# A change to a kernel

A Trainium2 kernel in Tile for eight cores. Each change is traced through the code before it is run; then its result is given, and at the end why.

## The inputs

From the reference program:

~~~python
kernel_name = 'mk_conv_seq_d2_conv_nchw192_r2_9e36c9'
~~~

The reference program's inputs, by name, type and shape, before any split over the cores:

~~~text
x: bfloat16 [8, 96, 64, 64]
L0_conv_plk_filter: bfloat16 [96, 1, 17, 17]
L0_conv_bn1_gamma: bfloat16 [96]
L0_conv_bn1_beta: bfloat16 [96]
L0_conv_bn1_mean: bfloat16 [96]
L0_conv_bn1_var: bfloat16 [96]
L0_conv_pw_weight: bfloat16 [96, 96]
L0_conv_bn2_gamma: bfloat16 [96]
L0_conv_bn2_beta: bfloat16 [96]
L0_conv_bn2_mean: bfloat16 [96]
L0_conv_bn2_var: bfloat16 [96]
L0_conv_se_w1: bfloat16 [32, 96]
L0_conv_se_b1: bfloat16 [32]
L0_conv_se_w2: bfloat16 [96, 32]
L0_conv_se_b2: bfloat16 [96]
L0_conv_gamma: bfloat16 [1]
L1_conv_ln_g: bfloat16 [96]
L1_conv_ln_b: bfloat16 [96]
L1_conv_W_in: bfloat16 [96, 384]
L1_conv_conv_w: bfloat16 [192, 4]
L1_conv_conv_b: bfloat16 [192]
L1_conv_W_xproj: bfloat16 [192, 38]
L1_conv_W_dt: bfloat16 [6, 192]
L1_conv_b_dt: bfloat16 [192]
L1_conv_A_log: bfloat16 [192, 16]
L1_conv_D: bfloat16 [192]
L1_conv_W_out: bfloat16 [192, 96]
~~~

## The kernel

This version passes the check below. Lines that stand in the diff are not repeated here, as marked.

~~~python
import numpy as np
import concourse.bass as bass
import concourse.tile as tile
from concourse import mybir
from concourse.kernels.custom_comms.mesh import (
    tile_mesh_allgather_device,
    tile_mesh_alltoall_device,
)
F32 = mybir.dt.float32
BF = mybir.dt.bfloat16
AF = mybir.ActivationFunctionType
ALU = mybir.AluOpType
GROUPS = [list(range(8))]
ALL = ("core_a", "core_b", "hbm")
def input_shard_spec():
    return {
        "L0_conv_plk_filter": (ALL, None, None, None),
        "L0_conv_bn1_gamma": (ALL,),
        "L0_conv_bn1_beta": (ALL,),
        "L0_conv_bn1_mean": (ALL,),
        "L0_conv_bn1_var": (ALL,),
    }
def rev(ap):
    a = [list(d) for d in ap.ap]
    st, n = a[-1]
    return bass.AP(ap.tensor, ap.offset + st * (n - 1), a[:-1] + [[-st, n]])
def raw(t, off, dims):
    a = t[:]
    return bass.AP(a.tensor, a.offset + off, dims)
def kernel(tc: tile.TileContext, ins: dict, outs: list) -> None:
    nc = tc.nc
    out = outs[0]
    pid = nc.partition_id()
    eye = np.eye(128, dtype=np.float32)
    flip = eye[::-1]
    cmat = np.zeros((128, 96), np.float32)
    cmat[0:96] = 96.0 * eye[0:96, 0:96] - 1.0
    consts = nc.inline_tensor(np.concatenate([eye, flip, np.tile(eye[:, 0:12], (1, 8)), cmat], 1), name="k_consts")
    x = ins["x"]
    g = lambda k: ins[k]
    KB = 1024
    with (
        tc.sbuf_pool(name="persist", bufs=1) as pp,
        tc.sbuf_pool(name="ov", bufs=1) as ov,
        tc.psum_pool(name="pg", bufs=1) as pg,
        tc.tile_pool(name="dram", bufs=1, space=bass.MemoryType.DRAM) as dp,
    ):
        O_D = (0, 16384)
        O_CR = 32768
        O_DA = 57344
        O_HH = O_DA + 5 * 4096
        O_HC = O_HH + 6144
        O_YB = O_HC + 6144
        O_MINE = O_YB + 4096
        O_TT = O_MINE + 2048
        O_DT = O_TT + 12288
        O_DTX = O_DT + 12288
# ... lines 58 to 63 stand in the diff
        bn1p = pp.tile([12, 4], BF, name="bn1p")
        for j, k in enumerate(("gamma", "beta", "mean", "var")):
            nc.gpsimd.dma_start(bn1p[:, j : j + 1], raw(g("L0_conv_bn1_" + k), 0, [[1, 12], [1, 1]]))
        cst = pp.tile([128, 448], F32, name="cst")
        nc.gpsimd.dma_start(cst[:], consts[:, :])
        cb = pp.tile([128, 352], BF, name="cb")
        ident = cb[:, 0:128]
        flipb = cb[:, 128:256]
        eps = pp.tile([96, 1], F32, name="eps")
        nc.vector.memset(eps[:], 1e-5)
        u = [pp.tile([128, 4096], BF, name=f"u{t}") for t in range(3)]
        z = [pp.tile([128, 4096], BF, name=f"z{t}") for t in range(2)]
        A = [pp.tile([128, 16], F32, name=f"A{t}") for t in range(2)]
        st = [pp.tile([128, 16], F32, name=f"st{t}") for t in range(3)]
        diagD = [pp.tile([128, 128], BF, name=f"diagD{t}") for t in range(2)]
        Wo = [pp.tile([128, 96], BF, name=f"Wo{t}") for t in range(3)]
        Fd = dp.tile([12 * 1152 + 128], BF, name="Fd")
        Cd = [dp.tile([16, 4096], BF, name=f"Cd{d}") for d in range(2)]
        Dd = [dp.tile([8 * 128 * 1024], BF, name=f"Dd{d}") for d in range(2)]
        def colload(dst, src, n, eng=None):
            (eng or nc.gpsimd).dma_start(dst, raw(src, 0, [[1, n], [1, 1]]))
        def bn_fold(p, name, n):
            s = pp.tile([n, 2], F32, name=name)
            r = pp.tile([n, 1], F32, name=name + "r")
            nc.scalar.activation(r[:], p[:, 3:4], AF.Ln, bias=eps[0:n, 0:1])
            nc.scalar.activation(r[:], r[:], AF.Exp, scale=-0.5)
            nc.vector.tensor_tensor(s[:, 0:1], p[:, 0:1], r[:], ALU.mult)
            nc.vector.tensor_tensor(r[:], p[:, 2:3], s[:, 0:1], ALU.mult)
            nc.vector.tensor_tensor(s[:, 1:2], p[:, 1:2], r[:], ALU.subtract)
            return s
        def nat(ap, jj):
            k, h = jj // 2, jj % 2
            return ap[:, k * 1024 : k * 1024 + 1024].rearrange("p (j h l) -> p h j l", h=2, l=64)[:, h]
        tri = (0, 1, 0)
        flip_flop = [0]
        def evac(o, i):
            flip_flop[0] ^= 1
            if flip_flop[0]:
                return nc.vector.tensor_copy(o, i)
            return nc.scalar.copy(o, i)
        def bank():
            return pg.tile([128, 512], F32, name="bank", bufs=8, offset=0)
        T = ov.tile([128, 108, 2, 64], BF, name="T", offset=0)
        xc = ov.tile([96, 4096], BF, name="xc", offset=27648)
        xbn = ov.tile([96, 4096], BF, name="xbn", offset=35840)
        xin = ov.tile([128, 12, 40, 8], BF, name="xin", offset=44032)
        Fs = ov.tile([12, 18, 64], BF, name="Fs", offset=51712)
        fl = ov.tile([12, 17, 17], BF, name="fl", offset=54016)
        zpad = ov.tile([12, 128], BF, name="zpad", offset=54656)
        ftail = ov.tile([12, 8], BF, name="ftail", offset=54912)
        send = ov.tile([128, 8, 12, 32], BF, name="send", offset=O_DA)
        recv = ov.tile([128, 8, 12, 32], BF, name="recv", offset=O_TT)
# ... lines 116 to 122 stand in the diff
        nc.vector.memset(Fs[:], 0.0)
        nc.sync.dma_start(raw(Fd, 12 * 1152, [[128, 1], [1, 128]]), zpad[0:1, :])
        with tc.high_priority():
            nc.vector.tensor_copy(Fs[:, 1:18, 55:64], fl[:, :, 0:9])
            nc.vector.tensor_copy(Fs[:].rearrange("c a b -> c (a b)")[:, 128:1152].rearrange("c (a b) -> c a b", b=64)[:, :, 0:8], fl[:, 0:16, 9:17])
            nc.vector.tensor_copy(ftail[:], fl[:, 16, 9:17])
            nc.sync.dma_start(raw(Fd, 0, [[1152, 12], [1, 1152]]), Fs[:].rearrange("c a b -> c (a b)"))
            nc.sync.dma_start(raw(Fd, 1152, [[1152, 12], [1, 8]]), ftail[:])
        for q in range(4):
            for b in range(2):
                lastT = nc.sync.dma_start(
                    T[b * 64 : b * 64 + 64, q * 27 : q * 27 + 27, :, :].rearrange("p m a w -> p (m a w)"),
                    raw(Fd, b * 64 + q * 27 * 128, [[1, 64], [1, 27 * 128]]),
                )
            for b in range(2):
                for e in range(2):
                    p0 = b * 64 + e * 32
                    nc.vector.memset(T[p0 : p0 + 32, q * 27 : q * 27 + 27, :, e * 56 : e * 56 + 8], 0.0)
        nc.vector.tensor_copy(cb[:, 0:256], cst[:, 0:256])
        nc.vector.tensor_copy(cb[:, 256:352], cst[:, 352:448])
        bn1f = bn_fold(bn1p, "bn1f", 12)
        ps = bank()
        nc.tensor.matmul(ps[0:96, 0:2], cst[0:12, 256:352], bn1f[:], start=True, stop=True)
        bn1s = pp.tile([96, 2], F32, name="bn1s")
        nc.vector.tensor_copy(bn1s[:], ps[0:96, 0:2])
        nc.vector.memset(xin[:, :, 0:4, :], 0.0)
        nc.vector.memset(xin[:, :, 36:40, :], 0.0)
        for h in range(4):
            sl = slice(h * 1024, h * 1024 + 1024)
            nc.vector.tensor_scalar(xbn[:, sl], xc[:, sl], bn1s[:, 0:1], bn1s[:, 1:2], ALU.mult, ALU.add)
        for i4 in range(8):
            ps = bank()
            for ii in range(4):
                i = i4 * 4 + ii
                nc.tensor.matmul(
                    ps[:, ii * 96 : ii * 96 + 96], xbn[:, i * 128 : i * 128 + 128], cb[0:96, 0:96], start=True, stop=True
                )
            evac(
                xin[:, :, 4 + i4 * 4 : 8 + i4 * 4, :].rearrange("p c i n -> p i c n"),
                ps[:, 0:384].rearrange("p (i n c) -> p i c n", c=12, n=8),
            )
        bn2p = pp.tile([96, 4], BF, name="bn2p")
        for j, k in enumerate(("gamma", "beta", "mean", "var")):
            colload(bn2p[:, j : j + 1], g("L0_conv_bn2_" + k), 96)
        bn2s = bn_fold(bn2p, "bn2s", 96)
        for c in range(12):
            ps = bank()
            for m in range(9):
                nc.tensor.matmul(
                    ps[:, 0:256],
                    T[:, c * 9 + m, :, :].rearrange("p a w -> p (a w)"),
                    xin[:, c, m : m + 32, :].rearrange("p i n -> p (i n)"),
                    start=(m == 0),
                    stop=(m == 8),
                )
            evac(
                send[:, :, c, :].rearrange("p n i -> p i n"),
                ps[:, 0:256].rearrange("p (i n) -> p i n", n=8),
            )
            if c in (5, 11):
                cs0, cs1 = {5: (0, 6), 11: (6, 12)}[c]
                tile_mesh_alltoall_device(
                    tc,
                    recv[:, :, cs0:cs1, :].rearrange("p r c i -> p r (c i)"),
                    send[:, :, cs0:cs1, :].rearrange("p r c i -> p r (c i)"),
# ... lines 188 to 198 stand in the diff
        nc.gpsimd.dma_start(misc[:, 2:3], raw(g("L0_conv_gamma"), 0, [[0, 96], [1, 1]]))
# ... lines 200 to 208 stand in the diff
            colload(vec[0][:, j : j + 1], g(k), 128)
            for r in range(2):
                nc.gpsimd.dma_start(vec[1][r * 64 : r * 64 + 64, j : j + 1], raw(g(k), 128, [[1, 64], [1, 1]]))
        al = [pp.tile([128, 16], BF, name=f"al{t}") for t in range(2)]
        nc.gpsimd.dma_start(al[0][:], raw(g("L1_conv_A_log"), 0, [[16, 128], [1, 16]]))
        Wxl = [pp.tile([128, 38], BF, name=f"Wxl{t}") for t in range(2)]
        nc.gpsimd.dma_start(Wxl[0][:], raw(g("L1_conv_W_xproj"), 0, [[38, 128], [1, 38]]))
        nc.gpsimd.dma_start(Wo[0][:], raw(g("L1_conv_W_out"), 0, [[96, 128], [1, 96]]))
        for r in range(2):
            sl = slice(r * 64, r * 64 + 64)
            nc.gpsimd.dma_start(al[1][sl, :], raw(g("L1_conv_A_log"), 128 * 16, [[16, 64], [1, 16]]))
# ... lines 220 to 233 stand in the diff
        pwl = pp.tile([96, 96], BF, name="pwl")
        nc.gpsimd.dma_start(pwl[:], g("L0_conv_pw_weight")[:, :])
        w1l = pp.tile([32, 96], BF, name="w1l")
        nc.gpsimd.dma_start(w1l[:], g("L0_conv_se_w1")[:, :])
# ... lines 238 to 274 stand in the diff
        ps = bank()
        nc.tensor.matmul(ps[0:96, 0:96], pwl[:], cb[0:96, 0:96], start=True, stop=True)
        nc.tensor.matmul(ps[0:96, 128:160], w1l[:], cb[0:32, 0:32], start=True, stop=True)
        nc.tensor.matmul(ps[0:32, 256:352], w2l[:], cb[0:96, 0:96], start=True, stop=True)
        nc.vector.tensor_copy(pwT[:], ps[0:96, 0:96])
# ... lines 280 to 299 stand in the diff
                hg[:, i4 * 512 : i4 * 512 + 512],
                ps[0:96, :],
                AF.Gelu,
                bias=bn2s[:, 1:2],
# ... lines 304 to 309 stand in the diff
        nc.vector.tensor_scalar_mul(pmb[:], pm[:], 1.0 / 4096)
        ps = bank()
        nc.tensor.matmul(ps[0:32, 0:1], w1T[:], pmb[:], start=True, stop=True)
        a1 = pp.tile([32, 1], BF, name="a1")
        nc.scalar.activation(a1[:], ps[0:32, 0:1], AF.Relu, bias=miscf[0:32, 0:1])
        ps = bank()
        nc.tensor.matmul(ps[0:96, 0:1], w2T[:], a1[:], start=True, stop=True)
        ag = pp.tile([96, 1], F32, name="ag")
        nc.scalar.activation(ag[:], ps[0:96, 0:1], AF.Tanh, bias=miscf[:, 1:2], scale=0.5)
        nc.vector.tensor_scalar(ag[:], ag[:], 1.0, miscf[:, 2:3], ALU.add, ALU.mult)
# ... lines 320 to 357 stand in the diff
                for k in range(4):
                    nc.tensor.matmul(
                        ps[po : po + dn, :],
                        Wc[:, k, d0 : d0 + dn],
                        src[:, 1 + k + j * 512 : 1 + k + j * 512 + 512],
                        start=(k == 0),
                        stop=(k == 3),
                    )
        def z_mm(ps, zi, j):
            if zi == 0:
                nc.tensor.matmul(ps[:], Win[:, 192:320], xnf[:, 4 + j * 512 : 516 + j * 512], start=True, stop=True)
            else:
                for src, po in ((xnf, 0), (xnb, 64)):
                    nc.tensor.matmul(
                        ps[po : po + 64, :], Win[:, 320:384], src[:, 4 + j * 512 : 516 + j * 512], start=True, stop=True
                    )
        def blk(ap):
            return ap.rearrange("p (j l) -> p j l", l=64)
        def cnat(ap, h):
            return ap.rearrange("p (j h l) -> p h j l", h=2, l=64)[:, h]
        class Chunk:
            pass
        def chunk_tiles(k):
# ... lines 381 to 387 stand in the diff
        def xproj_mm(ps, k, h):
            for t in range(3):
                nc.tensor.matmul(ps[:], Wx2[:, t, :], nat(u[t], 2 * k + h), start=(t == 0), stop=(t == 2))
        def bt_mm(ps, k):
            for j in range(8):
                for t in range(3):
                    nc.tensor.matmul(
                        ps[:, j * 32 : j * 32 + 32],
                        u[t][:, (k * 8 + j) * 128 : (k * 8 + j) * 128 + 128],
                        WxB[:, t, :],
                        start=(t == 0),
                        stop=(t == 2),
                    )
        def diag_write(c, d):
            for h in range(2):
                nc.sync.dma_start(
                    raw(Dd[d], h * 64 * 1024, [[1040, 64], [128 * 1024, 8], [1, 16]]), c.BT[h * 64 : h * 64 + 64, :, d, :]
                )
        def c_write(c, k):
            for d in range(2):
                nc.sync.dma_start(Cd[d][:, k * 1024 : k * 1024 + 1024], c.dtr[64 * d + 6 : 64 * d + 22, :])
        def dt_mm(ps, c, t, h):
            nc.tensor.matmul(ps[:], WdF[:, t, :], c.dtr[:, h * 512 : h * 512 + 512], start=True, stop=True)
        def dtx_mul(c, k, t, h):
# ... lines 412 to 424 stand in the diff
            nc.sync.dma_start(
                Dt[:].rearrange("p j l s -> p j (l s)"), raw(Dd[d], 0, [[1024, 128], [128 * 1024, 8], [1, 1024]])
            )
            Dcur[d, k] = Dt
# ... lines 429 to 489 stand in the diff
                    mm(ps)
                    old = list(pend)
                    pend.clear()
                    pend.append(lambda: ev(ps))
# ... lines 494 to 513 stand in the diff
            def silu():
                flush()
                for t in range(3):
                    sl = u[t][:, k * 1024 : k * 1024 + 1024]
                    nc.scalar.activation(sl, sl, AF.Silu)
                for zi, kk in zl:
                    sl = z[zi][:, kk * 1024 : kk * 1024 + 1024]
                    nc.scalar.activation(sl, sl, AF.Silu)
                nc.scalar.preload_act_table_set("natural_log_exp_and_others")
            slots.append(silu)
            pair(lambda ps: bt_mm(ps, k), lambda ps: nc.scalar.copy(c.BT[:].rearrange("p a d s -> p (a d s)"), ps[:, 0:256]))
            for h in range(2):
                pair(lambda ps, h=h: xproj_mm(ps, k, h), lambda ps, h=h: nc.scalar.copy(c.dtr[:, h * 512 : h * 512 + 512], ps[:]))
            def wr():
                flush()
                diag_write(c, 0)
# ... lines 530 to 550 stand in the diff
            b0 = 4096 - n0 - 512
            ps = pg.tile([96, 512], F32, name="bgb", bufs=2, offset=12288)
            nc.tensor.matmul(ps[:], Wo[0][:], u[0][:, n0 : n0 + 512], start=True, stop=False)
            nc.tensor.matmul(ps[:], Wo[1][:], u[1][:, n0 : n0 + 512], start=False, stop=False)
            nc.tensor.matmul(ps[:], Wo[2][:], rev(u[1][:, b0 : b0 + 512]), start=False, stop=False)
            nc.tensor.matmul(ps[:], Wo[0][:], rev(u[2][:, b0 : b0 + 512]), start=False, stop=True)
            mine = ov.tile([96, 512], BF, name="mine", bufs=2, offset=O_MINE)
            nc.scalar.copy(mine[:], ps[:])
            every = ov.tile([96, 8, 512], BF, name="every", bufs=2, offset=O_XN)
            tile_mesh_allgather_device(tc, every[:], mine[:], "R p f -> S p R f", replica_groups=GROUPS)
            nc.sync.dma_start(out[:, :, :, :].rearrange("b c h w -> c b (h w)")[:, :, n0 : n0 + 512], every[:])
        units = []
        for k in range(4):
            for t in range(3):
                for h0, nh in ((0, 1), (1, 1)) if (k == 3 and t == 2) else ((0, 2),):
                    for s in range(16):
                        units.append((k, t, s, h0, nh))
        NU = len(units)
        dAs, bs, hs_, Crs, yp = {}, {}, {}, {}, {}
        def emit_exp(n):
            k, t, s, h0, nh = units[n]
            dA = ov.tile([128, 1024], F32, name="dA", bufs=5, offset=O_DA)
            nc.scalar.activation(
                dA[:, 0 : nh * 512], C[k].dt[t][:, h0 * 512 : (h0 + nh) * 512], AF.Exp, scale=A[tri[t]][:, s : s + 1]
            )
            dAs[n] = dA
# ... lines 577 to 582 stand in the diff
                for j in range(8):
# ... lines 584 to 590 stand in the diff
                            ds = slice(d * 64, d * 64 + 64)
                            nc.tensor.matmul(
                                bps[ds, i, ocol], C[k].dtxT[hs, j, 1, ds], Dcur[d, k][hs, j, :, s], start=True, stop=True
                            )
            bs[n] = bps
            if k < 3 and s == 15:
                if t == 1:
                    d_load(k + 1, 0)
                if t == 2:
                    d_load(k + 1, 1)
        def emit_cload(n):
            k, t, s, h0, nh = units[n]
            if s % 4:
                return
            w = nh * 512
            c0 = k * 1024 + h0 * 512
            Cr = ov.tile([128, 4, 1024], BF, name="Cr", bufs=3, offset=O_CR)
            for d, lo, n_ in (((t // 2, 0, 128),) if t != 1 else ((0, 0, 64), (1, 64, 64))):
                nc.sync.dma_start(Cr[lo : lo + n_, :, 0:w], raw(Cd[d], s * 4096 + c0, [[0, n_], [4096, 4], [1, w]]))
            for i in range(4):
                Crs[n + i] = Cr
        def emit_scan(n):
            k, t, s, h0, nh = units[n]
            w = nh * 512
            hh = ov.tile([128, 1024], BF, name="hh", bufs=3, offset=O_HH)
            nc.vector.tensor_tensor_scan(
                hh[:, 0:w],
                dAs.pop(n)[:, 0:w],
                bs.pop(n)[:].rearrange("p a b -> p (a b)")[:, 0:w],
                0.0 if k == 0 else st[t][:, s : s + 1],
                ALU.mult,
                ALU.add,
            )
            hs_[n] = hh
        def emit_state(n):
            k, t, s, h0, nh = units[n]
            if k < 3 or (nh == 1 and h0 == 0):
                nc.scalar.copy(st[t][:, s : s + 1], hs_[n][:, nh * 512 - 1 : nh * 512])
        def emit_c(n):
            k, t, s, h0, nh = units[n]
            w = nh * 512
            if s == 0 and h0 == 0:
                yp[k, t] = pg.tile([128, 2, 512], F32, name="yps", offset=8192)
            hC = ov.tile([128, 1024], BF, name="hC", bufs=3, offset=O_HC)
            nc.gpsimd.tensor_tensor(hC[:, 0:w], hs_[n][:, 0:w], Crs[n][:, s % 4, 0:w], ALU.mult)
            for i in range(nh):
                nc.tensor.matmul(
                    yp[k, t][:, h0 + i, :], ident, hC[:, i * 512 : i * 512 + 512], start=(s == 0 and h0 == 0), stop=(s == 15 and h0 == 1)
                )
        def finish(n):
            k, t, s, h0, nh = units[n]
            if s != 15:
                return
            yps = yp[k, t]
            c0 = k * 1024 + h0 * 512
            w = nh * 512
            if h0 == 0:
                for h in range(2):
                    nc.tensor.matmul(yps[:, h, :], diagD[tri[t]][:], nat(u[t], 2 * k + h), start=(h >= nh), stop=(h < nh))
            zz = z[tri[t]][:, c0 : c0 + w] if t < 2 else rev(z[0][:, 4096 - c0 - w : 4096 - c0])
            yb = ov.tile([128, 1024], BF, name="yb", bufs=2, offset=O_YB)
            nc.scalar.copy(yb[:, 0:w], yps[:].rearrange("p a b -> p (a b)")[:, h0 * 512 : h0 * 512 + w])
# ... lines 653 to 659 stand in the diff
        bg = []
        cnt = 0
        for n in range(NU):
            k, t, s, h0, nh = units[n]
            if t == 0 and s == 0:
                bg = background(k + 1) if k < 3 else []
                cnt = 0
            emit_cload(n)
            if n + LE < NU:
                emit_exp(n + LE)
            if n + 1 < NU:
                emit_b(n + 1)
            emit_scan(n)
            if n >= 1:
                emit_state(n - 1)
# ... lines 675 to 682 stand in the diff
~~~

## The check

Each version is built for the chip and then run in the instruction-level simulator with its race detector on. The run must end, and the outputs must be finite and agree with the reference within bounds. A version can fail by a data race, a semaphore race, a deadlock, NaN or inf, wrong values, a read of memory that it has not written, or a refusal by the build. The simulator fills memory that was never written with NaN and refuses most reads of bytes that still belong to an earlier tile. Tile gives a tile its slot at its first write; tiles of one tag take their slots in the order in which the code first writes them, while other ready work may be reordered; a deadlock over slots is found when the kernel is built.

## Change 1, to the kernel above

~~~diff
--- before.py
+++ after.py
@@ -58,6 +58,7 @@
         O_DTR = O_DTX + 6144
         O_BT = O_DTR + 4096
         O_XN = O_BT + 1024
+        O_X = O_XN + 16448
         msched = tc.manual_schedule(engines={mybir.EngineType.Activation})
         msched.__enter__()
         nc.scalar.preload_act_table_set("natural_log_exp_and_others")
@@ -116,7 +117,7 @@
         zt = ov.tile([128, 1024], BF, name="zt", offset=O_DTR)
         nc.sync.dma_start(fl[:], g("L0_conv_plk_filter")[:, :, :, :].rearrange("c o h w -> c (o h) w"))
         for n in range(8):
-            (nc.scalar, nc.sync)[n % 2].dma_start(
+            nc.scalar.dma_start(
                 xc[n * 12 : n * 12 + 12, :], x[n, bass.ds(pid * 12, 12), :, :].rearrange("c h w -> c (h w)")
             )
         nc.vector.memset(zpad[:], 0.0)
@@ -188,11 +189,11 @@
                     replica_groups=GROUPS,
                 )
         ones = pp.tile([96, 96], BF, name="ones")
-        nc.gpsimd.memset(ones[:], 1.0)
+        nc.vector.memset(ones[:], 1.0)
         eps96 = pp.tile([96, 1], F32, name="eps96")
-        nc.gpsimd.memset(eps96[:], 96.0 * 96.0 * 1e-5)
-        nc.gpsimd.memset(Wo[1][:], 0.0)
-        nc.gpsimd.memset(Wo[2][:], 0.0)
+        nc.vector.memset(eps96[:], 96.0 * 96.0 * 1e-5)
+        nc.vector.memset(Wo[1][:], 0.0)
+        nc.vector.memset(Wo[2][:], 0.0)
         misc = pp.tile([96, 5], BF, name="misc")
         colload(misc[0:32, 0:1], g("L0_conv_se_b1"), 32)
         colload(misc[:, 1:2], g("L0_conv_se_b2"), 96)
@@ -200,9 +201,9 @@
         colload(misc[:, 3:4], g("L1_conv_ln_g"), 96)
         colload(misc[:, 4:5], g("L1_conv_ln_b"), 96)
         miscf = pp.tile([96, 5], F32, name="miscf")
-        nc.gpsimd.tensor_copy(miscf[0:32, 0:1], misc[0:32, 0:1])
-        nc.gpsimd.tensor_copy(miscf[:, 1:5], misc[:, 1:5])
-        nc.gpsimd.tensor_scalar_mul(miscf[:, 1:3], miscf[:, 1:3], 0.5)
+        nc.vector.tensor_copy(miscf[0:32, 0:1], misc[0:32, 0:1])
+        nc.vector.tensor_copy(miscf[:, 1:5], misc[:, 1:5])
+        nc.vector.tensor_scalar_mul(miscf[:, 1:3], miscf[:, 1:3], 0.5)
         vec = [pp.tile([128, 3], BF, name=f"vec{t}") for t in range(2)]
         vecf = [pp.tile([128, 3], F32, name=f"vecf{t}") for t in range(2)]
         for j, k in enumerate(("L1_conv_conv_b", "L1_conv_b_dt", "L1_conv_D")):
@@ -220,14 +221,14 @@
             nc.gpsimd.dma_start(Wxl[1][sl, :], raw(g("L1_conv_W_xproj"), 128 * 38, [[38, 64], [1, 38]]))
             nc.gpsimd.dma_start(Wo[1 + r][sl, :], raw(g("L1_conv_W_out"), 128 * 96, [[96, 64], [1, 96]]))
         WdF = pp.tile([128, 3, 128], BF, name="WdF")
-        nc.gpsimd.memset(WdF[:], 0.0)
+        nc.vector.memset(WdF[:], 0.0)
         wd = g("L1_conv_W_dt")
         nc.gpsimd.dma_start(WdF[0:6, 0, :], wd[:, 0:128])
         nc.gpsimd.dma_start(WdF[64:70, 2, :], wd[:, 0:128])
         nc.gpsimd.dma_start(WdF[0:6, 1, 0:64], wd[:, 128:192])
         nc.gpsimd.dma_start(WdF[64:70, 1, 64:128], wd[:, 128:192])
         Win = pp.tile([128, 384], BF, name="Win")
-        nc.gpsimd.memset(Win[96:128, :], 0.0)
+        nc.vector.memset(Win[96:128, :], 0.0)
         nc.gpsimd.dma_start(Win[0:96, :], g("L1_conv_W_in")[:, :])
         cw = pp.tile([96, 768], BF, name="cw")
         nc.gpsimd.dma_start(cw[:], raw(g("L1_conv_conv_w"), 0, [[0, 96], [1, 768]]))
@@ -238,37 +239,39 @@
         w2l = pp.tile([96, 32], BF, name="w2l")
         nc.gpsimd.dma_start(w2l[:], g("L0_conv_se_w2")[:, :])
         Wc = pp.tile([128, 4, 192], BF, name="Wc")
-        nc.gpsimd.memset(Wc[96:128, :, :], 0.0)
+        nc.vector.memset(Wc[96:128, :, :], 0.0)
         cwv = cw[:].rearrange("p (d k) -> p k d", k=4)
         for k in range(4):
-            nc.gpsimd.tensor_tensor(Wc[0:96, k, :], Win[0:96, 0:192], cwv[:, k, :], ALU.mult)
+            nc.vector.tensor_tensor(Wc[0:96, k, :], Win[0:96, 0:192], cwv[:, k, :], ALU.mult)
         Wx2 = pp.tile([128, 3, 128], BF, name="Wx2")
         WxB = pp.tile([128, 3, 32], BF, name="WxB")
-        nc.gpsimd.memset(Wx2[:], 0.0)
-        nc.gpsimd.memset(WxB[:], 0.0)
+        nc.vector.memset(Wx2[:], 0.0)
+        nc.vector.memset(WxB[:], 0.0)
         for rows, t, wl, c, cB in (
             (slice(0, 128), 0, 0, 0, 0),
             (slice(0, 128), 2, 0, 64, 16),
             (slice(0, 64), 1, 1, 0, 0),
             (slice(64, 128), 1, 1, 64, 16),
         ):
-            nc.gpsimd.tensor_copy(Wx2[rows, t, c : c + 6], Wxl[wl][rows, 0:6])
-            nc.gpsimd.tensor_copy(Wx2[rows, t, c + 6 : c + 22], Wxl[wl][rows, 22:38])
-            nc.gpsimd.tensor_copy(WxB[rows, t, cB : cB + 16], Wxl[wl][rows, 6:22])
+            nc.vector.tensor_copy(Wx2[rows, t, c : c + 6], Wxl[wl][rows, 0:6])
+            nc.vector.tensor_copy(Wx2[rows, t, c + 6 : c + 22], Wxl[wl][rows, 22:38])
+            nc.vector.tensor_copy(WxB[rows, t, cB : cB + 16], Wxl[wl][rows, 6:22])
         for t in range(2):
-            nc.gpsimd.tensor_copy(vecf[t][:], vec[t][:])
-            nc.gpsimd.tensor_scalar_mul(diagD[t][:], ident, vecf[t][:, 2:3])
+            nc.vector.tensor_copy(vecf[t][:], vec[t][:])
+            nc.vector.tensor_scalar_mul(diagD[t][:], ident, vecf[t][:, 2:3])
+        msk = pp.tile([128, 64], BF, name="msk")
+        nc.vector.tensor_tensor(msk[:], ident[:, 0:64], ident[:, 64:128], ALU.add)
         xnf = ov.tile([128, 4100], BF, name="xnf", offset=O_XN)
         xnb = ov.tile([128, 4100], BF, name="xnb", offset=O_XN + 8224)
         for xn in (xnf, xnb):
-            nc.gpsimd.memset(xn[96:128, :], 0.0)
-            nc.gpsimd.memset(xn[0:96, 0:4], 0.0)
-        xr = ov.tile([96, 4096], BF, name="xr", offset=O_DA + 8192)
+            nc.vector.memset(xn[96:128, :], 0.0)
+            nc.vector.memset(xn[0:96, 0:4], 0.0)
+        xr = ov.tile([96, 4096], BF, name="xr", offset=O_X)
         with tc.issue_after(lastT.ins):
             nc.sync.dma_start(xr[:], x[bass.ds(pid, 1), :, :, :].rearrange("a c h w -> (a c) (h w)"))
         nc.scalar.preload_act_table(AF.Gelu)
         h1 = ov.tile([96, 4096], BF, name="h1", offset=0)
-        hg = ov.tile([96, 4096], BF, name="hg", offset=O_DA)
+        hg = ov.tile([96, 4096], BF, name="hg", offset=O_D[1])
         pwT = pp.tile([96, 96], BF, name="pwT")
         w1T = pp.tile([96, 32], BF, name="w1T")
         w2T = pp.tile([32, 96], BF, name="w2T")
@@ -280,20 +283,16 @@
         nc.vector.tensor_copy(w1T[:], ps[0:96, 128:160])
         nc.vector.tensor_copy(w2T[:], ps[0:32, 256:352])
         acc = pp.tile([96, 8], F32, name="acc")
-        for i4 in range(8):
+        msched.__exit__(None, None, None)
+        msched = tc.manual_schedule(engines={mybir.EngineType.Activation, mybir.EngineType.PE})
+        msched.__enter__()
+        def h1_part(i4):
             ps = bank()
             for ii in range(4):
                 i = i4 * 4 + ii
                 nc.tensor.matmul(ps[0:96, ii * 128 : ii * 128 + 128], recv[:, :, :, i].rearrange("p r c -> p (r c)"), flipb, start=True, stop=True)
-            first = nc.vector.tensor_copy(h1[:, i4 * 512 : i4 * 512 + 512], ps[0:96, :])
-            if i4 == 1:
-                with tc.issue_after(first.ins):
-                    nc.vector.memset(zt[:], 0.0)
-                for d in range(2):
-                    for e in range(2):
-                        nc.sync.dma_start(
-                            raw(Dd[d], e * 524288, [[4096, 128], [1024, 4], [1, 1024]]), raw(zt, 0, [[1024, 128], [0, 4], [1, 1024]])
-                        )
+            return nc.vector.tensor_copy(h1[:, i4 * 512 : i4 * 512 + 512], ps[0:96, :])
+        def pw_part(i4):
             ps = bank()
             nc.tensor.matmul(ps[0:96, :], pwT[:], h1[:, i4 * 512 : i4 * 512 + 512], start=True, stop=True)
             nc.scalar.activation(
@@ -304,6 +303,29 @@
                 scale=bn2s[:, 0:1],
                 accum_out=acc[:, i4 : i4 + 1],
             )
+        LAG = 2
+        for i4 in range(8 + LAG):
+            if i4 < 8:
+                first = h1_part(i4)
+            if i4 >= LAG:
+                pw_part(i4 - LAG)
+            if i4 == 1:
+                with tc.issue_after(first.ins):
+                    nc.vector.memset(zt[:], 0.0)
+                for d in range(2):
+                    for e in range(2):
+                        nc.sync.dma_start(
+                            raw(Dd[d], e * 524288, [[4096, 128], [1024, 4], [1, 1024]]), raw(zt, 0, [[1024, 128], [0, 4], [1, 1024]])
+                        )
+        cen = {}
+        def ln_pre(hf):
+            ps = bank()
+            nc.tensor.matmul(
+                ps[0:96, :], cb[0:96, 256:352], xr[:, hf * 512 : hf * 512 + 512], start=True, stop=False
+            )
+            cen[hf] = ps
+        for hf in (0, 7, 1, 6):
+            ln_pre(hf)
         pm = pp.tile([96, 1], F32, name="pm")
         nc.vector.reduce_sum(pm[:], acc[:], axis=mybir.AxisListType.X)
         pmb = pp.tile([96, 1], BF, name="pmb")
@@ -320,38 +342,31 @@
         nc.scalar.preload_act_table_set("natural_log_exp_and_others")
         cs = pp.tile([96, 96], BF, name="cs")
         nc.vector.tensor_scalar_mul(cs[:], cb[0:96, 256:352], ag[:, 0:1])
-        xm = {}
-        def ln_stats(q):
-            xm[q] = ov.tile([96, 1024], BF, name="xm", bufs=4, offset=O_DA + 16384)
-            lnv = ov.tile([96, 1024], F32, name="lnv", offset=O_DA + 24576)
-            sqs = []
-            for hf in range(2):
-                sl = slice(q * 1024 + hf * 512, q * 1024 + hf * 512 + 512)
-                ps = bank()
-                nc.tensor.matmul(ps[0:96, :], cb[0:96, 256:352], xr[:, sl], start=True, stop=False)
-                nc.tensor.matmul(ps[0:96, :], cs[:], hg[:, sl], start=False, stop=True)
-                nc.vector.tensor_copy(xm[q][:, hf * 512 : hf * 512 + 512], ps[0:96, :])
-                sq = ov.tile([96, 512], BF, name="sq", bufs=2, offset=O_DA + 32768)
-                nc.scalar.activation(sq[:], ps[0:96, :], AF.Square, scale=1.0 / 96)
-                ps2 = bank()
-                nc.tensor.matmul(ps2[0:96, :], ones[:], sq[:], start=True, stop=True)
-                sqs.append(ps2)
-            return lnv, sqs
-        def ln_apply(q, stats):
-            lnv, sqs = stats
-            rstd = ov.tile([96, 1024], BF, name="rstd", bufs=2, offset=O_DA + 28672)
-            for hf in range(2):
-                hs = slice(hf * 512, hf * 512 + 512)
-                nc.scalar.activation(lnv[:, hs], sqs[hf][0:96, :], AF.Ln, bias=eps96[:, 0:1], scale=96.0)
-                nc.scalar.activation(rstd[:, hs], lnv[:, hs], AF.Exp, scale=-0.5)
-                nc.vector.tensor_tensor(xm[q][:, hs], xm[q][:, hs], rstd[:, hs], ALU.mult)
-        def ln_f(q):
+        xm, sqd, lnv = {}, {}, {}
+        def ln_center(hf):
+            xm[hf] = ov.tile([96, 512], BF, name="xm", bufs=8, offset=O_D[1] + 8192)
+            nc.tensor.matmul(cen[hf][0:96, :], cs[:], hg[:, hf * 512 : hf * 512 + 512], start=False, stop=True)
+            nc.vector.tensor_copy(xm[hf][:], cen[hf][0:96, :])
+            sqd[hf] = ov.tile([96, 512], BF, name="sq", bufs=2, offset=O_CR + 22528)
+            nc.vector.tensor_tensor(sqd[hf][:], xm[hf][:], xm[hf][:], ALU.mult)
+        def ln_var(hf):
+            ps = bank()
+            nc.tensor.matmul(ps[0:96, :], ones[:], sqd[hf][:], start=True, stop=True)
+            return ps
+        def ln_ln(hf, src):
+            lnv[hf] = ov.tile([96, 512], F32, name="lnv", bufs=2, offset=O_CR + 16384)
+            nc.scalar.activation(lnv[hf][:], src, AF.Ln, bias=eps96[:, 0:1], scale=1.0 / 96)
+        def ln_apply(hf):
+            rstd = ov.tile([96, 512], BF, name="rstd", bufs=2, offset=O_CR + 20480)
+            nc.scalar.activation(rstd[:], lnv[hf][:], AF.Exp, scale=-0.5)
+            nc.vector.tensor_tensor(xm[hf][:], xm[hf][:], rstd[:], ALU.mult)
+        def ln_f(hf):
             nc.vector.tensor_scalar(
-                xnf[0:96, 4 + q * 1024 : 4 + q * 1024 + 1024], xm[q][:], miscf[:, 3:4], miscf[:, 4:5], ALU.mult, ALU.add
-            )
-        def ln_b(q):
-            o = 4 + 4096 - (q + 1) * 1024
-            nc.vector.tensor_scalar(xnb[0:96, o : o + 1024], rev(xm[q][:]), miscf[:, 3:4], miscf[:, 4:5], ALU.mult, ALU.add)
+                xnf[0:96, 4 + hf * 512 : 4 + hf * 512 + 512], xm[hf][:], miscf[:, 3:4], miscf[:, 4:5], ALU.mult, ALU.add
+            )
+        def ln_b(hf):
+            o = 4 + 4096 - (hf + 1) * 512
+            nc.vector.tensor_scalar(xnb[0:96, o : o + 512], rev(xm[hf][:]), miscf[:, 3:4], miscf[:, 4:5], ALU.mult, ALU.add)
         def inproj_mm(ps, t, j):
             parts = (((xnf, 0, 128, 0),), ((xnf, 128, 64, 0), (xnb, 128, 64, 64)), ((xnb, 0, 128, 0),))[t]
             for src, d0, dn, po in parts:
@@ -381,7 +396,8 @@
             c = Chunk()
             c.dtr = ov.tile([128, 1024], BF, name="dtr", bufs=2, offset=O_DTR)
             c.dt = [ov.tile([128, 1024], BF, name=f"dt{t}", bufs=2, offset=O_DT + t * 4096) for t in range(3)]
-            c.dtx = [ov.tile([128, 1024], BF, name=f"dtx{t}", offset=O_DTX + t * 2048) for t in range(3)]
+            if k == 0:
+                c.dtx = [ov.tile([128, 1024], BF, name=f"dtx{t}", offset=O_DTX + t * 2048) for t in range(3)]
             c.dtxT = ov.tile([128, 8, 3, 128], BF, name="dtxT", bufs=2, offset=O_TT)
             c.BT = ov.tile([128, 8, 2, 16], BF, name="BT", bufs=2, offset=O_BT)
             return c
@@ -412,13 +428,14 @@
             nc.vector.tensor_tensor(
                 cnat(c.dtx[t][:], h), blk(c.dt[t][:, h * 512 : h * 512 + 512]), nat(u[t], 2 * k + h), ALU.mult
             )
-        def tr_mm(ps, c, j):
-            for t in range(3):
-                nc.tensor.matmul(
-                    ps[:, t * 128 : t * 128 + 128], c.dtx[t][:, j * 128 : j * 128 + 128], ident, start=True, stop=True
-                )
-        def tr_out(c, j):
-            return c.dtxT[:, j, :, :].rearrange("p t d -> p (t d)")
+        def tr_mm(ps, c, t, e):
+            for j in range(4):
+                o = (e * 4 + j) * 128
+                nc.tensor.matmul(ps[:, j * 128 : j * 128 + 128], c.dtx[t][:, o : o + 128], ident, start=True, stop=True)
+        def tr_out(c, t, e):
+            return c.dtxT[:, e * 4 : e * 4 + 4, t, :]
+        def tr_in(ps):
+            return ps[:].rearrange("p (j d) -> p j d", d=128)
         Dcur = {}
         def d_load(k, d):
             Dt = ov.tile([128, 8, 64, 16], BF, name=f"D{d}", offset=O_D[d])
@@ -429,61 +446,80 @@
         for t in range(2):
             nc.scalar.activation(A[t][:], al[t][:], AF.Exp)
             nc.gpsimd.tensor_scalar_mul(A[t][:], A[t][:], -1.0)
-        s0 = ln_stats(0)
-        s3 = ln_stats(3)
-        ln_apply(0, s0)
-        ln_apply(3, s3)
-        ln_f(0)
-        ln_b(3)
         C = {0: chunk_tiles(0)}
         c = C[0]
-        for t in range(3):
-            for h in range(2):
+        four = (0, 7, 1, 6)
+        var = {}
+        for i, hf in enumerate(four):
+            ln_center(hf)
+            if i >= 1:
+                var[four[i - 1]] = ln_var(four[i - 1])
+        var[6] = ln_var(6)
+        for hf in four:
+            ln_ln(hf, var[hf][0:96, :])
+            ln_apply(hf)
+            (ln_f if hf < 2 else ln_b)(hf)
+        for h in range(2):
+            for t in (0, 2, 1):
                 ps = bank()
                 inproj_mm(ps, t, h)
                 nc.scalar.activation(nat(u[t], h), blk(ps[:]), AF.Silu, bias=vecf[tri[t]][:, 0:1])
-        ln_f(3)
-        ln_b(0)
-        ps = bank()
-        bt_mm(ps, 0)
-        nc.vector.tensor_copy(c.BT[:].rearrange("p a d s -> p (a d s)"), ps[:, 0:256])
+        for j in range(2):
+            ps = bank()
+            z_mm(ps, 0, j)
+            nc.scalar.activation(z[0][:, j * 512 : j * 512 + 512], ps[:], AF.Silu)
+        nc.scalar.preload_act_table(AF.Softplus)
+        ps_bt = bank()
+        bt_mm(ps_bt, 0)
+        ps_x = [bank(), bank()]
+        for h in range(2):
+            xproj_mm(ps_x[h], 0, h)
+        nc.vector.tensor_copy(c.BT[:].rearrange("p a d s -> p (a d s)"), ps_bt[:, 0:256])
         diag_write(c, 0)
         diag_write(c, 1)
         for h in range(2):
-            ps = bank()
-            xproj_mm(ps, 0, h)
-            nc.vector.tensor_copy(c.dtr[:, h * 512 : h * 512 + 512], ps[:])
+            (nc.vector.tensor_copy, nc.scalar.copy)[h](c.dtr[:, h * 512 : h * 512 + 512], ps_x[h][:])
         c_write(c, 0)
         d_load(0, 0)
-        for zi, j in ((0, 0), (0, 1), (1, 0), (1, 1), (0, 6), (0, 7)):
-            ps = bank()
-            z_mm(ps, zi, j)
-            nc.scalar.activation(z[zi][:, j * 512 : j * 512 + 512], ps[:], AF.Silu)
-        for t in range(3):
+        Dq = ov.tile([128, 8, 64, 4], BF, name="Dq", offset=O_YB)
+        for eng, j0, j1 in ((nc.vector, 0, 5), (nc.gpsimd, 5, 8)):
+            n = j1 - j0
+            eng.tensor_tensor(
+                Dq[:, j0:j1],
+                c.BT[:, j0:j1, 0, 0:4].unsqueeze(2).to_broadcast([128, n, 64, 4]),
+                msk[:].unsqueeze(1).unsqueeze(3).to_broadcast([128, n, 64, 4]),
+                ALU.mult,
+            )
+        def soft_mm(t):
             for h in range(2):
                 ps = bank()
                 dt_mm(ps, c, t, h)
                 nc.scalar.activation(c.dt[t][:, h * 512 : h * 512 + 512], ps[:], AF.Softplus, bias=vecf[tri[t]][:, 1:2])
                 dtx_mul(c, 0, t, h)
+        def tr_part(t, engs):
+            for e in range(2):
+                ps = bank()
+                tr_mm(ps, c, t, e)
+                engs[e](tr_out(c, t, e), tr_in(ps))
+        for t in range(3):
+            soft_mm(t)
         nc.scalar.preload_act_table_set("natural_log_exp_and_others")
-        s1 = ln_stats(1)
-        s2 = ln_stats(2)
-        for j in range(8):
-            ps = bank()
-            tr_mm(ps, c, j)
-            nc.vector.tensor_copy(tr_out(c, j), ps[:, 0:384])
-        ln_apply(1, s1)
-        ln_apply(2, s2)
-        for q in (1, 2):
-            ln_f(q)
-            ln_b(q)
-        d_load(0, 1)
+        tr_part(0, (nc.vector.tensor_copy, nc.vector.tensor_copy))
+        later = (2, 3, 4, 5)
+        msched.__exit__(None, None, None)
+        msched = tc.manual_schedule(engines={mybir.EngineType.Activation})
+        msched.__enter__()
         def bg_bank():
             return pg.tile([128, 512], F32, name="bgb", bufs=2, offset=12288)
+        ZL = {1: ((1, 0), (0, 3)), 2: ((0, 1), (0, 2), (1, 1)), 3: ((1, 2), (1, 3))}
         def background(k):
             c = C[k] = chunk_tiles(k)
             slots = []
             pend = []
+            def flush():
+                for o in pend:
+                    o()
+                pend.clear()
             def pair(mm, ev):
                 def f():
                     ps = bg_bank()
@@ -494,20 +530,51 @@
                     for o in old:
                         o()
                 slots.append(f)
-            def flush():
-                for o in pend:
-                    o()
-                pend.clear()
             def upre(t, h):
                 def ev(ps):
                     nc.scalar.activation(nat(u[t], 2 * k + h), blk(ps[:]), AF.Identity, bias=vecf[tri[t]][:, 0:1])
                 pair(lambda ps: inproj_mm(ps, t, 2 * k + h), ev)
             def zpre(zi, j):
                 pair(lambda ps: z_mm(ps, zi, j), lambda ps: nc.scalar.copy(z[zi][:, j * 512 : j * 512 + 512], ps[:]))
+            if k == 1:
+                for t in (1, 2):
+                    for e in range(2):
+                        pair(
+                            lambda ps, t=t, e=e: tr_mm(ps, C[0], t, e),
+                            lambda ps, t=t, e=e: nc.scalar.copy(tr_out(C[0], t, e), tr_in(ps)),
+                        )
+                for hf in (2, 5, 3, 4):
+                    def cmm(ps, hf=hf):
+                        sl = slice(hf * 512, hf * 512 + 512)
+                        nc.tensor.matmul(ps[0:96, :], cb[0:96, 256:352], xr[:, sl], start=True, stop=False)
+                        nc.tensor.matmul(ps[0:96, :], cs[:], hg[:, sl], start=False, stop=True)
+                    def cev(ps, hf=hf):
+                        xm[hf] = ov.tile([96, 512], BF, name="xm", bufs=8, offset=O_D[1] + 8192)
+                        sqd[hf] = ov.tile([96, 512], BF, name="sq", bufs=2, offset=O_CR + 22528)
+                        nc.scalar.copy(xm[hf][:], ps[0:96, :])
+                        nc.scalar.activation(sqd[hf][:], ps[0:96, :], AF.Square)
+                    def vmm(ps, hf=hf):
+                        nc.tensor.matmul(ps[0:96, :], ones[:], sqd[hf][:], start=True, stop=True)
+                    def vev(ps, hf=hf):
+                        ln_ln(hf, ps[0:96, :])
+                        ln_apply(hf)
+                        ln_f(hf)
+                        ln_b(hf)
+                    pair(cmm, cev)
+                    slots.append(flush)
+                    pair(vmm, vev)
+                slots.append(flush)
+                def rest():
+                    for hf in (0, 1):
+                        ln_b(hf)
+                    for hf in (6, 7):
+                        ln_f(hf)
+                    d_load(0, 1)
+                slots.append(rest)
             for t in range(3):
                 for h in range(2):
                     upre(t, h)
-            zl = [(1, k)] + ([(0, k)] if k < 3 else [])
+            zl = ZL[k]
             for zi, kk in zl:
                 for h in range(2):
                     zpre(zi, 2 * kk + h)
@@ -530,21 +597,29 @@
                 diag_write(c, 1)
                 c_write(c, k)
             slots.append(wr)
+            pre = [
+                ov.tile([128, 1024], F32, name=f"pre{t}", offset=(O_X, O_X + 4096, O_DTX + 2048)[t]) for t in range(3)
+            ]
+            for t in range(3):
+                for h in range(2):
+                    pair(
+                        lambda ps, t=t, h=h: dt_mm(ps, c, t, h),
+                        lambda ps, t=t, h=h: nc.scalar.copy(pre[t][:, h * 512 : h * 512 + 512], ps[:]),
+                    )
             def soft():
+                flush()
                 for t in range(3):
-                    for h in range(2):
-                        ps = bg_bank()
-                        dt_mm(ps, c, t, h)
-                        nc.scalar.activation(
-                            c.dt[t][:, h * 512 : h * 512 + 512], ps[:], AF.Softplus, bias=vecf[tri[t]][:, 1:2]
-                        )
-                        dtx_mul(c, k, t, h)
+                    nc.scalar.activation(c.dt[t][:], pre[t][:], AF.Softplus, bias=vecf[tri[t]][:, 1:2])
                 nc.scalar.preload_act_table_set("natural_log_exp_and_others")
-            slots.append(lambda: None)
-            slots.append(lambda: None)
+                c.dtx = [ov.tile([128, 1024], BF, name=f"dtx{t}", offset=O_DTX + t * 2048) for t in range(3)]
             slots.append(soft)
-            for j in range(8):
-                pair(lambda ps, j=j: tr_mm(ps, c, j), lambda ps, j=j: nc.scalar.copy(tr_out(c, j), ps[:, 0:384]))
+            for t in range(3):
+                slots.append(lambda t=t: [dtx_mul(c, k, t, h) for h in range(2)])
+            for t in range(3):
+                for e in range(2):
+                    pair(
+                        lambda ps, t=t, e=e: tr_mm(ps, c, t, e), lambda ps, t=t, e=e: nc.scalar.copy(tr_out(c, t, e), tr_in(ps))
+                    )
             slots.append(flush)
             return slots
         def out_piece(n0):
@@ -577,6 +652,7 @@
         def emit_b(n):
             k, t, s, h0, nh = units[n]
             bps = pg.tile([128, 2, 512], F32, name="bps", bufs=2, offset=0)
+            dsrc = Dq if n < 4 else Dcur.get((t // 2, k))
             for i in range(nh):
                 h = h0 + i
                 hs = slice(h * 64, h * 64 + 64)
@@ -584,7 +660,7 @@
                     ocol = slice(j * 64, j * 64 + 64)
                     if t != 1:
                         nc.tensor.matmul(
-                            bps[:, i, ocol], C[k].dtxT[hs, j, t, :], Dcur[t // 2, k][hs, j, :, s], start=True, stop=True
+                            bps[:, i, ocol], C[k].dtxT[hs, j, t, :], dsrc[hs, j, :, s], start=True, stop=True
                         )
                     else:
                         for d in range(2):
@@ -653,7 +729,7 @@
             nc.vector.tensor_tensor(u[t][:, c0 : c0 + w], yb[:, 0:w], zz, ALU.mult)
             for q in {(2, 1): (4, 5), (2, 2): (2, 3), (3, 1): (6, 7), (3, 2): (1 - h0,)}.get((k, t), ()):
                 out_piece(q * 512)
-        LE = 3
+        LE = 4
         for n in range(LE):
             emit_exp(n)
         emit_b(0)
@@ -675,8 +751,9 @@
                 emit_c(n - 1)
                 finish(n - 1)
             cnt += 1
-            if bg and cnt > 2:
-                bg.pop(0)()
+            for _ in range(2 if n < 10 else 1):
+                if bg and (cnt > 2 or k == 0):
+                    bg.pop(0)()
         emit_c(NU - 1)
         finish(NU - 1)
         msched.__exit__(None, None, None)
~~~

### Trace

1. Hunks in order.
   - New `O_X = O_XN + 16448`; all eight `xc` loads are now on the scalar queue.
   - Weight preparation moves from gpsimd to vector. A new `msk` is added.
   - `xr` moves to `O_X`; `hg` moves to `O_D[1]`.
   - PE joins the manual order for the prologue. h1 and pointwise are split with `LAG = 2`; `ln_pre` holds four banks in `cen`.
   - LayerNorm runs in 512-column halves. `xm` has 8 bufs at `O_D[1] + 8192`; `lnv`, `rstd` and `sq` sit at `O_CR + 16384`, `+20480` and `+22528`.
   - `tr_mm` works per (t, e); `Dq` at `O_YB` feeds units 0 to 3.
   - The background for k=1 gains transposes, four LayerNorm halves and `rest`. `ZL` replaces the old z list; `pre` tiles are added; `LE` is 4; two slots are popped per unit while n < 10.

2. Space. The offsets are O_DA 57344, O_HH 77824, O_HC 83968, O_YB 90112, O_TT 96256, O_DT 108544, O_DTX 120832, O_DTR 126976, O_BT 131072, O_XN 132096 and O_X 148544. `xr` ends at 156736. The printed persist tiles, each padded to 32 bytes, add up as follows: 43520 through `z`, then 1408 for A, st, diagD and Wo, then about 7800 for the weights and small tiles, giving about 52736. The sum is 209472. The Trainium skill's SBUF page leaves about 208 KiB, 212992 bytes, so roughly 3.5 KB remain. It fits on the printed lines.

3. Is `Dq` the same operand as D? `diag_write` puts BT row p at offset `1040*p`, which is l=p, within each half. `msk` is `ident[:, 0:64] + ident[:, 64:128]`, which is one exactly at l = p mod 64. `Dq[p,j,l,s]` is therefore the same diagonal for d=0, s=0..3, and units 0..3 are t=0, s=0..3. Its 4096 bytes cover both `yb` buffers, whose first write is in `finish(15)`. The operands are SBUF on vector and gpsimd, which is legal. Closed.

4. Do the moved memsets and casts keep their producers? Names and slices are unchanged and the matching loads still surround them. `WdF`, `Win` and `Wc` are cleared in the same places in the code. Closed.

5. PSUM in the prologue, with PE in code order. `cen` holds four of the eight banks, and the SE matmuls use the others. The order is center 0, center 7, var 0, center 1, var 7, center 6, var 1, var 6. `sq` has two buffers: sq(1) needs var 0, which PE issues before center 1; sq(6) needs var 7, likewise earlier. Each `cen` group is alone in its bank, so no start flag clears another group. Closed.

6. LayerNorm coverage. Prologue `ln_f` covers 0 and 1, and `ln_b` covers 7 and 6, which land at columns 4 and 516 of `xnb`. That feeds j=0,1. In the background, halves 2, 5, 3, 4 go both ways before `upre`, which for k=1 reads j=2,3, that is xnf 2,3 and xnb from 5,4. `rest` supplies the others. The scale is consistent: sq is now unscaled, and Ln uses 1/96 where it was (1/96)² times 96. Closed.

7. z order. k=0,t=1 needs z1 chunk 0 and t=2 needs z0 chunk 3, both in `ZL[1]`; silu is slot 28, popped at n=18, before `finish(31)`. k=1,t=0 needs z0 chunk 1: in background(2) silu is the thirteenth slot, at cnt 15, n=62, and `finish(63)` runs at n=64. Closed, narrowly.

8. Can `D1` take `O_D[1]` while `hg` or `xm` is needed? xm(0) stays live until `rest`, where `ln_b(0)` precedes `d_load(0, 1)`. D1 covers all of xm, so it cannot come early. `pre[2]` overlays dtx1 and dtx2; the new `c.dtx` is written after the Softplus that reads `pre`. Closed.

9. Now `lnv`, `rstd` and `sq` against `Cr`. `Cr` has `bufs=3, offset=O_CR`, 8192 bytes each, so buffer 2 spans O_CR+16384 to O_CR+24576. That is exactly the span of lnv (2×2048), rstd (2×1024) and sq (2×1024). `emit_cload` makes a Cr at n=0, 4 and 8. Does the background finish with the span before the third Cr?

10. Run the slots. The list is four transposes (0–3), then per half three slots: hf 2 at 4–6, hf 5 at 7–9, hf 3 at 10–12, hf 4 at 13–15, then flush 16 and rest 17. Unit n pops 2n and 2n+1. So `cev(2)`, writing sq, runs at n=2; `vmm(4)` at n=7; `vev(4)`, with its `ln_ln`, only in flush 16 at n=8. But `emit_cload(8)` stands at the top of n=8, before that pop. In code order the third Cr therefore precedes lnv(4) by one slot.

11. Who waits then? If Cr(8) holds buffer 2, lnv(4) waits until Cr(8) is released by `hC` of units 8..11. `ln_ln` is on Activation, which stays in manual code order. Behind it at n=9 stands `emit_state(8)`, a `nc.scalar.copy` reading hh(8). `hh` has `bufs=3`, so hh(11) needs hh(8) freed, hence that copy. hC(11) needs hh(11). The cycle is lnv(4), hC(11), hh(11), state(8), lnv(4).

12. Could Cr(8) instead take buffer 0, freed after hC(3)? If the allocator takes any free buffer at that moment, yes, and the tail of step 11 is avoided. Is there an earlier opening, however? Cr(8) is a sync-queue DMA whose only data dependence is `c_write(c, 0)`. Sync is not in the manual list. Buffer 2 is free between the prologue's last rstd reader and sq(2) at n=2.

13. If Cr(8) is placed in that window, `cev(2)` on Activation waits for hC(11). `emit_exp(11)` is issued at n=7, behind `cev(2)` in the manual order, so dA(11), hh(11) and hC(11) never come. The cycle closes more tightly.

14. The remaining place: eight `xc` loads on one queue fill disjoint partitions of one tile, and its readers are tracked. It closes.

15. Weighing. The arithmetic, coverage, space and banks hold. The exposed line is `sq`/`lnv` living in Cr's third buffer while Activation is fixed in code order. Either the early placement or a rotating buffer choice gives a slot cycle, found at build. Only a Cr(8) placed late, into buffer 0, escapes. The forecast is deadlock, with real room for a pass because the buffer choice is not printed.

Verdict before the run: it deadlocks (chance of passing: 41 in 100).

### Result

The version passed the check.

## Why change 1 passed

A near version read memory that it had not written, or went out of bounds:

~~~text
concourse.bass_interp.WorkerFailure: Worker process crashed during simulation: 1 (exit code 1), 2 (exit code 1), 3 (exit code 1), 4 (exit code 1), 5 (exit code 1), 6 (exit code 1), 7 (exit code 1), 8 (exit code 1)
Worker 1 raised RuntimeError: Attempt to read data for sbuf tensor z0_128 (id: 13) accessed memory that's partially uninitialized
(The other workers' errors are in this exception's `raised`, and on stderr.)
~~~

From that version to this one:

~~~diff
--- before.py
+++ after.py
@@ -465,4 +465,8 @@
                 inproj_mm(ps, t, h)
                 nc.scalar.activation(nat(u[t], h), blk(ps[:]), AF.Silu, bias=vecf[tri[t]][:, 0:1])
+        for j in range(2):
+            ps = bank()
+            z_mm(ps, 0, j)
+            nc.scalar.activation(z[0][:, j * 512 : j * 512 + 512], ps[:], AF.Silu)
         nc.scalar.preload_act_table(AF.Softplus)
         ps_bt = bank()
@@ -508,5 +512,5 @@
         def bg_bank():
             return pg.tile([128, 512], F32, name="bgb", bufs=2, offset=12288)
-        ZL = {1: ((0, 0), (1, 0), (0, 3)), 2: ((0, 1), (0, 2), (1, 1)), 3: ((1, 2), (1, 3))}
+        ZL = {1: ((1, 0), (0, 3)), 2: ((0, 1), (0, 2), (1, 1)), 3: ((1, 2), (1, 3))}
         def background(k):
             c = C[k] = chunk_tiles(k)
~~~

The place where the two versions part is the first `finish`. At n=16, `finish(n - 1)` handles unit 15 (k=0, t=0) and reads `z[tri[t]][:, c0 : c0 + w]`, that is z0 columns 0 to 1023. The pops stand after it in the same trip. The added prologue loop, `z_mm(ps, 0, j)` with its `AF.Silu` for j=0,1, writes all 1024 columns before any unit, so the read is covered.

The near version lacked that loop and put `(0, 0)` first in `ZL[1]`. Its zpre slots for z0 chunk 0 are 24 and 25, and slot s from 20 on is popped at n=s-10. Because `pair` evacuates one slot late, columns 0–511 are written in slot 25 at n=15, and columns 512–1023 in slot 26 at n=16, after `finish(15)`. Silu is slot 30, n=20. This fits "z0_128 ... partially uninitialized". The message names only the tensor; among the printed readers of z0, only the gate product in `finish` stands before the writes of columns it reads, since each Silu over z0 comes after its own columns are evacuated.

The rule, from the code and the message: a dependence follows code order, so a write placed after a read cannot feed it.

The other gate chunks hold: z1 chunk 0 and z0 chunk 3 are ready at n=18, before the finishes at n=32 and n=48. The build also found no slot cycle over `Cr`.

On a chip. No chip run of this version is shown, and a pass in the simulator leaves that open.

The trace in hindsight. Step 7 checked the gates from k=0, t=1 onward and skipped k=0, t=0, the one the near version broke. `finish(15)` and the prologue loop `z_mm(ps, 0, j)` are both printed, so the read could have been closed there. Its counts for the other gates are right.

Step 15 went wrong. The overlap of `sq`, `rstd` and `lnv` with Cr's third buffer is real, and the cycles of steps 11 and 13 hold as the conditionals they are stated to be. But the forecast assumed, unchecked, that Cr(8) takes that buffer before the background LayerNorm is done with it. Step 12 itself gave the way out: Cr(0) is freed after hC(3), and that buffer has no LayerNorm tile over it. A placement that the trace has not ruled out is not one the scheduler must choose. The passing build shows that no such cycle arose; which buffer Cr(8) took is not shown. Step 15's claim that only buffer 0 escapes is also too narrow: buffer 1, freed after hC(7), has no LayerNorm tile over it either. Step 15 should have ranked the cycle as a possibility beside a printed escape rather than as the forecast.

To carry over. When a tile's writer moves between a prologue and a background slot list, compute the trip of its last write, counting the delayed evacuation and the pops that stand after `finish`, against its first reader, beginning with unit group k=0, t=0.
